# A change to a kernel

A Trainium2 kernel in raw Bass. Each change is traced through the code before it is run; then its result is given, and at the end why.

## The inputs

From the reference program:

~~~python
kernel_name = 'mk_adaln_d1_jaxref_r4_6d898b'
~~~

The reference program's inputs, by name, type and shape:

~~~text
L0_attn_x: float32 [2, 2048, 256]
L0_attn_qkv_w: float32 [768, 256]
L0_attn_qkv_b: float32 [768]
L0_attn_proj_w: float32 [256, 256]
L0_attn_proj_b: float32 [256]
L0_ffn_gate_w: float32 [8, 256]
L0_ffn_gate_b: float32 [8]
L0_ffn_expert_bias: float32 [8]
L0_ffn_w1: float32 [8, 256, 1024]
L0_ffn_b1: float32 [8, 1024]
L0_ffn_w2: float32 [8, 1024, 256]
L0_ffn_b2: float32 [8, 256]
L0_c: float32 [2, 256]
L0_wmod: float32 [256, 1536]
~~~

## The kernel

This version passes the check below. Parts that the changes do not touch are left out, as marked.

~~~python
from contextlib import ExitStack
import numpy as np
import concourse.bass as bass
from concourse import mybir
ALU = mybir.AluOpType
ACT = mybir.ActivationFunctionType
AX = mybir.AxisListType.X
F32 = mybir.dt.float32
F32R = mybir.dt.float32r
I32 = mybir.dt.int32
U32 = mybir.dt.uint32
P = 128
B, N, D = 2, 2048, 256
H, HD = 16, 16
F, E = 1024, 8
T = B * N // P
# ... lines 17 to 34 left out
PIECES = 2
# ... lines 36 to 41 left out
def open_sem(ctx, nc, stage):
    return lambda name: ctx.enter_context(nc.semaphore(f"{stage}_{name}"))
def open_mem(ctx, nc, stage):
    sb = lambda name, shape, dt=F32: ctx.enter_context(nc.sbuf_tensor(f"{stage}_{name}", shape, dt))
    ps = lambda name, shape, dt=F32: ctx.enter_context(nc.psum_tensor(f"{stage}_{name}", shape, dt))
    return sb, ps
def front(nc, g):
# ... lines 49 to 51 left out
    with ExitStack() as ctx:
# ... lines 53 to 83 left out
        first_keys = g.K[1][:].bitcast(F32)
# ... lines 85 to 123 left out
        def _(sp):
            xd = g.x.rearrange("b (t p) d -> p (b t) d", p=P)
            def load_x(i):
                lot = slice(i * T // LOTS, (i + 1) * T // LOTS)
# ... lines 128 to 171 left out
        def _(pool):
            nc.gpsimd.memset(g.ident[:], 0.0).then_inc(set_up, 1)
            pool.wait_ge(set_up, 1)
            nc.gpsimd.affine_select(out=g.ident[:], in_=g.ident[:], compare_op=ALU.not_equal, fill=1.0, base=0,
# ... lines 176 to 189 left out
        def _(act):
# ... lines 191 to 229 left out
            for q in range(ROUND):
# ... lines 231 to 238 left out
                if q == CHUNKS + 1:
                    act.wait_ge(first_keys_in, 96)
                    nc.scalar.copy(g.K[0][:], first_keys).then_inc(high_keys, 1)
# ... lines 242 to 250 left out
        def _(dve):
# ... lines 252 to 260 left out
            def statistics(b, first, last):
                for t in range(first, last):
                    if t % (T // LOTS) == 0:
                        dve.wait_ge(s_x[(b * TB + t) // (T // LOTS)], 16)
# ... lines 265 to 341 left out
            for q in range(ROUND):
# ... lines 343 to 377 left out
                if q == 6:
# ... lines 379 to 383 left out
                    nc.vector.scalar_tensor_tensor(g.K[0][:], g.K[0][:].bitcast(F32), minus[:, 1:2], first_keys,
# ... lines 385 to 389 left out
        def _(pe):
# ... lines 391 to 543 left out
class Statistics:
# ... lines 545 to 551 left out
    def add(self, i, products, source):
        for n in (2 * i, 2 * i + 1):
            self.dve.wait_ge(products, n + 1)
            x = self.g.X[:, 2 * n:2 * n + 2, :]
            self.nc.vector.tensor_add(x, x, source(n)).then_inc(self.g.added, 1)
    def gather(self, i, lot):
        nc, g = self.nc, self.g
        for t in range(CH // P):
            self.dve.wait_ge(g.added, 2 * i + t // 2 + 1)
# ... lines 561 to 592 left out
def attention(nc, g):
# ... lines 594 to 608 left out
    with ExitStack() as ctx:
        sem = open_sem(ctx, nc, "att")
        sb, ps = open_mem(ctx, nc, "att")
        K, QM = g.K, g.QM
# ... lines 613 to 688 left out
        def _(sp):
# ... lines 690 to 792 left out
        def _(pool):
# ... lines 794 to 838 left out
            def split_keys(unit, i):
# ... lines 840 to 843 left out
                nc.gpsimd.tensor_copy(K[i][:], g.KS[:]).then_inc(high_keys, 1)
                pool.wait_ge(high_keys, unit)
                pool.sem_inc(g.tick_pool)
                low_keys(nc, pool, K[i], g.KS, keys_split, 2 * (unit - 1))
# ... lines 848 to 906 left out
        def _(pe):
            def score_pair(s, r, kt, ab):
                if kt == 0 and ab == 0:
                    pe.wait_ge(shifts_placed, 16 * HEADS * (s + 1))
                for hh in range(2):
# ... lines 912 to 914 left out
                    nc.tensor.matmul(PS[score_bank(i)][:], K[r % BODY // CHUNKS][rows, ab, kt * P:(kt + 1) * P],
                                     QE[r % 2][rows, ab, :], start=True, stop=True).then_inc(scores, 1)
            def pair_product(bank, r, it, n):
# ... lines 918 to 923 left out
                for hh in range(2):
                    rows = slice(64 * hh, 64 * hh + ROWS)
                    last = nc.tensor.matmul(PM[bank][:, hh, :], QM[r % 2][rows, ab, qt * P:(qt + 1) * P],
                                            K[u][rows, ab, kc * CH:(kc + 1) * CH], start=True, stop=True)
# ... lines 928 to 957 left out
            def first_projection(m):
# ... lines 959 to 964 left out
                if m % (2 * KD) == 0:
                    pe.wait_ge(first_scaled, t // (CH // P) + 1)
                    if n >= 4:
                        pe.wait_ge(g.added, n - 3)
# ... lines 969 to 1011 left out
        def _(act):
# ... lines 1013 to 1044 left out
        def _(dve):
# ... lines 1046 to 1098 left out
def piece(w, c):
    n = w.shape[1] // PIECES
    return w[:, c * n:(c + 1) * n, :]
def piece(w, c):
    n = w.shape[1] // PIECES
    return w[:, c * n:(c + 1) * n, :]
def tail(nc, g):
# ... lines 1106 to 1109 left out
    RING = 4
    KS = B * N // FT
    with ExitStack() as ctx:
# ... lines 1113 to 1122 left out
        lift = sb("lift", [P, T])
# ... lines 1124 to 1126 left out
        hot = sb("hot", [P, T, E])
# ... lines 1128 to 1132 left out
        slotf = sb("slotf", [P, T])
# ... lines 1134 to 1142 left out
        psy = [ps(f"psy{i}", [P, 2, D]) for i in range(RING)]
# ... lines 1144 to 1150 left out
        products, added, h_ready = g.products, g.added, g.h_ready
# ... lines 1152 to 1171 left out
        def _(sp):
# ... lines 1173 to 1187 left out
            for i in range(LOTS):
                sp.wait_ge(added, 2 * i + 2)
# ... lines 1190 to 1192 left out
            sp.wait_ge(g.scattered, 16 * T)
            sp.dma_start(g.first_rows, g.hs[0:FT, :].rearrange("(s p) d -> p s d", p=P)).then_inc(g.first_rows_in, 16)
        @block.gpsimd
        def _(pool):
# ... lines 1197 to 1202 left out
            nc.gpsimd.affine_select(out=from_here[:], in_=from_here[:], compare_op=ALU.is_ge, fill=0.0, base=0,
# ... lines 1204 to 1207 left out
            for r in range(len(ROUNDS)):
                pool.wait_ge(h_ready, ROUNDS[r][1])
                pool.wait_ge(slots_set, r + 1)
                for t in range(LT * ROUNDS[r][0], LT * ROUNDS[r][1]):
                    nc.gpsimd.indirect_dma_start(g.hs, bass.IndirectOffsetOnAxis(g.slot[:, t:t + 1], 0),
                                                 g.rows_all[:, t * RW:(t + 1) * RW], None).then_inc(g.scattered, 16)
        @block.scalar
        def _(act):
# ... lines 1216 to 1244 left out
            for c in range(PIECES):
# ... lines 1246 to 1254 left out
            for c in range(PIECES):
# ... lines 1256 to 1260 left out
        def _(dve):
# ... lines 1262 to 1309 left out
            def taken(n):
                return psy[n % RING][:]
# ... lines 1312 to 1331 left out
            part.add(7, products, taken)
            part.gather(7, lot(7))
            modulate(6)
            choose(2)
            part.invert(7, lot(7))
            settle(2)
            part.modulated(7)
            choose(3)
            settle(3)
            choose(4)
            settle(4)
            dve.wait_ge(totals, 1)
            first_of = first.rearrange("p (a e k) -> p a e k", a=2, e=E)
            for a in range(2):
                ins = nc.vector.tensor_tensor(more[:, a, :, :], totals_out.unsqueeze(2).to_broadcast([P, E, KS]),
                                              first_of[:, a, :, :], ALU.is_gt)
            then(ins)
            then(nc.vector.reduce_sum(tiles[:], more[:], AX))
            then(nc.vector.tensor_sub(tiles[:, 1, :], tiles[:, 1, :], tiles[:, 0, :]))
            each = tiles[:].rearrange("p a e -> p (a e)")
            then(nc.vector.tensor_tensor_scan(end[:], ones[:, 0:2 * E], each, 0.0, ALU.mult, ALU.add))
            nc.vector.tensor_tensor(past[:, 0, :, :], end[:, 0:2 * E - 1].unsqueeze(1).to_broadcast([P, NT, 2 * E - 1]),
                                    number.unsqueeze(2).to_broadcast([P, NT, 2 * E - 1]), ALU.is_le)
            then(nc.vector.tensor_sub(origin[:], end[:], each))
            then(nc.vector.scalar_tensor_tensor(origin[:], origin[:], -2.0, begin, ALU.mult, ALU.add))
            then(nc.vector.scalar_tensor_tensor(origin[:, E:2 * E], tiles[:, 0, :], 2.0, origin[:, E:2 * E],
                                                ALU.mult, ALU.add))
            then(nc.vector.tensor_sub(leap[:], origin[:, 1:2 * E], origin[:, 0:2 * E - 1]))
            then(nc.vector.tensor_mul(past[:, 1, :, :], past[:, 0, :, :],
                                      leap[:].unsqueeze(1).to_broadcast([P, NT, 2 * E - 1])))
            then(nc.vector.reduce_sum(table[:], past[:], AX))
            then(nc.vector.scalar_tensor_tensor(table[:, 1, :], number, 2.0, table[:, 1, :], ALU.mult, ALU.add))
            then(nc.vector.tensor_scalar(past[:, 0, :, 0], table[:, 0, :], float(E), -float(E), ALU.is_ge, ALU.mult))
            nc.vector.tensor_tensor(g.which[:], table[:, 0, :], past[:, 0, :, 0], ALU.add)
            nc.vector.tensor_copy(g.blk[:], table[:, 1, :]).then_inc(small, 1)
            for c in range(PIECES):
                dve.wait_ge(g.w1_hi, c + 1)
                nc.vector.tensor_tensor(piece(g.w1_part[1], c), piece(g.w1_first, c),
                                        piece(g.w1_part[0], c).bitcast(F32), ALU.subtract).then_inc(g.w1_lo, 1)
        @block.tensor
        def _(pe):
            def project(i, half):
                c, n = i - CHUNKS, 2 * i + half
                pe.wait_ge(g.second_scaled, c + 1)
                if n >= 2 * CHUNKS + RING:
                    pe.wait_ge(added, n - RING + 1)
                for t in range(2):
                    at = 2 * half + t
                    for k in range(KD):
                        last = nc.tensor.matmul(psy[n % RING][:, t, :], heads(g, c)[:, k, at * P:(at + 1) * P],
                                                g.wpg[:, 1, k, :], start=k == 0, stop=k == KD - 1)
                last.then_inc(products, 1)
            def turn(n):
                if n >= 2:
                    pe.wait_ge(turned_copied, n - 1)
                for t in range(2):
                    for c in range(KD):
                        last = nc.tensor.transpose(pst[n % 2][:, t, c, :], g.H2[:, 2 * n + t, c * P:(c + 1) * P],
                                                   g.ident[:])
                last.then_inc(turned, 1)
            def gate(n):
                pe.wait_ge(turned_copied, n + 1)
                r, first_lot = round_of(n // 2)
                if first_lot and n % 2 == 0:
                    pe.wait_ge(logits_taken, r)
                for t in range(2):
                    at = 2 * n + t - LT * ROUNDS[r][0]
                    for c in range(KD):
                        last = nc.tensor.matmul(logits_out[:, at, :], hT[n % 2][:, t, c, :], gw[:, c, :],
                                                start=c == 0, stop=c == KD - 1)
                last.then_inc(logits, 1)
            def rank(r):
                n = size(r)
                h = hot[:, of_round(r), :]
                ranks_out = ranks_all[:, 0:n, :]
                pe.wait_ge(hot_set, r + 1)
                pe.wait_ge(sofar_set, r + 2)
                if r:
                    pe.wait_ge(slots_set, r)
                nc.tensor.matmul(ranks_out, from_here[:], h, start=True, stop=False)
# ... lines 1412 to 1417 stand in the diff
                turn(2 * i + 1)
            def gate_lot(i):
                gate(2 * i)
                gate(2 * i + 1)
            project(4, 0)
            project(4, 1)
            turn_lot(0)
            project(5, 0)
            turn_lot(1)
            project(5, 1)
            pe.wait_ge(s_par, 64)
            pe.wait_ge(s_set, 5)
            gate_lot(0)
            gate_lot(1)
            turn_lot(2)
            project(6, 0)
            project(6, 1)
            turn_lot(3)
            rank(0)
            gate_lot(2)
            gate_lot(3)
            project(7, 0)
# ... lines 1440 to 1458 stand in the diff
    RING = 4
    BY_ACT = HPAIRS - 1
    with ExitStack() as ctx:
        sem = open_sem(ctx, nc, "ffn")
        sb, ps = open_mem(ctx, nc, "ffn")
        raw = [g.rows_all[:, i * KD * F:(i + 1) * KD * F] for i in range(4)]
        w1 = [raw[2 * i].rearrange("p (k f) -> p k f", k=KD) for i in range(2)]
        w2 = [raw[2 * i + 1].rearrange("p (f d) -> p f d", f=KF) for i in range(2)]
        w1_part = [g.w1_part, [g.K[0][:, i, :].rearrange("p (k x) -> p k x", k=KD) for i in range(2)]]
        w2_part = [g.w2_part, [g.K[1][:, i, :].rearrange("p (f d) -> p f d", f=KF) for i in range(2)]]
        b1 = [sb(f"b1_{i}", [P, KF]) for i in range(2)]
        b2 = [sb(f"b2_{i}", [P, D]) for i in range(2)]
        hid = g.KS[:].rearrange("p a n -> p (a n)")[:, 0:KF * FT].rearrange("p (f n) -> p f n", f=KF)
        X = g.X[:].rearrange("p t d -> p (t d)")
        rows = [X[:, i * SUB * RW:(i + 1) * SUB * RW].rearrange("p (s d) -> p s d", s=SUB) for i in range(RING)]
        numbers = [r[:, :, D:D + 1].bitcast(I32) for r in rows]
        token_at = RING * SUB * RW
        tokens = [X[:, token_at + i * SUB * 2 * D:token_at + (i + 1) * SUB * 2 * D].rearrange("p (s d) -> p s d", s=SUB)
                  for i in range(2)]
        hid_part = [sb(f"hid_{part}", [P, KF, FT], F32R) for part in ("hi", "lo")]
        hT = [[g.QM[i][:, part, :].rearrange("p (k n) -> p k n", k=KD) for part in range(2)] for i in range(2)]
        y = [g.QS[:, i, :].rearrange("p (s d) -> p s d", s=SUB) for i in range(2)]
        pst = [ps(f"pst{i}", [P, KD, FT]) for i in range(2)]
        psh = [ps(f"psh{i}", [P, 2, FT]) for i in range(4)]
        psy = [ps(f"psy{i}", [P, SUB, D]) for i in range(2)]
        in_w1 = [sem(f"in_w1_{i}") for i in range(2)]
        in_w2 = [sem(f"in_w2_{i}") for i in range(2)]
        in_b1 = [sem(f"in_b1_{i}") for i in range(2)]
        in_b2 = [sem(f"in_b2_{i}") for i in range(2)]
        in_rows = [g.first_rows_in] + [sem(f"in_rows{i}") for i in range(1, RING)]
        fetched = [sem(f"fetched{i}") for i in range(2)]
        sent = [sem(f"sent{i}") for i in range(2)]
        w1_hi, w2_hi = g.w1_hi, g.w2_hi
        w1_lo, w2_lo = g.w1_lo, sem("w2_lo")
        turned, hT_hi, hT_lo = sem("turned"), sem("hT_hi"), sem("hT_lo")
        layer1, hidden = sem("layer1"), sem("hidden")
        hid_hi, hid_lo = sem("hid_hi"), sem("hid_lo")
        layer2, summed, gated, y_ready = sem("layer2"), sem("summed"), sem("gated"), sem("y_ready")
        block = ctx.enter_context(nc.Block())
        out_rows = g.out.rearrange("b n d -> (b n) d")
        def nth(k):
            return (k + 1) // 2
        def there(k):
            return 0 <= k < NT
        def parts(k):
            return SUB if k < NT - HALVES else 1
        def so_far(k):
            return sum(parts(j) for j in range(k % 2, k + 1, 2))
        def wide(k):
            return slice(0, parts(k) * P)
        @block.sync
        def _(sp):
            for k in range(NT):
                par = k % 2
                at = sp.value_load(g.blk[0:1, k:k + 1], min_val=0, max_val=g.hs.shape[0] // P - SUB)
                e = sp.value_load(g.which[0:1, k:k + 1], min_val=0, max_val=E - 1)
                if k >= RING:
                    sp.wait_ge(sent[par], 16 * so_far(k - RING))
                if k:
                    sp.dma_start(rows[k % RING][:, 0:parts(k), :], g.hs.rearrange("(k p) d -> k p d", p=P)
                                 [bass.ds(at, parts(k))].rearrange("s p d -> p s d")).then_inc(in_rows[k % RING], 16)
                if k >= 1:
                    if k >= 3:
                        sp.wait_ge(w1_lo, PIECES * (k - 1))
                    sp.dma_start(w1[par], g.w1[bass.ds(e, 1)].rearrange("o (k p) f -> p (o k) f", p=P)
                                 ).then_inc(in_w1[par], 16)
                if k >= 2:
                    sp.wait_ge(hidden, HPAIRS * (k - 1))
                sp.dma_start(b1[par][:], g.b1T[bass.ds(e, 1)].rearrange("o p k -> p (o k)")).then_inc(in_b1[par], 16)
                if k >= 1:
                    if k >= 3:
                        sp.wait_ge(w2_lo, PIECES * (k - 1))
                    sp.dma_start(w2[par], g.w2[bass.ds(e, 1)].rearrange("o (k p) d -> p (o k) d", p=P)
                                 ).then_inc(in_w2[par], 16)
                if k >= 2:
                    sp.wait_ge(summed, k - 1)
                sp.dma_start(b2[par][:], g.b2[bass.ds(e, 1)].rearrange("o d -> (o d)").partition_broadcast(P)
                             ).then_inc(in_b2[par], 16)
            for par in range(2):
                sp.wait_ge(sent[par], 16 * so_far(NT - 1 - (NT - 1 - par) % 2))
        @block.gpsimd
        def _(pool):
# ... lines 1541 to 1563 left out
        def _(act):
            def first_weights(k):
                act.wait_ge(in_w1[k % 2], 16 * nth(k))
                for c in range(PIECES):
                    nc.scalar.copy(piece(w1_part[k % 2][0], c), piece(w1[k % 2], c)).then_inc(w1_hi, 1)
            def second_weights(k):
# ... lines 1570 to 1572 left out
                else:
                    act.wait_ge(w1_lo, PIECES)
                    act.wait_ge(w2_lo, PIECES)
                for c in range(PIECES):
# ... lines 1577 to 1602 left out
        def _(dve):
# ... lines 1604 to 1607 left out
            def low_weights(k):
                w = w2[k % 2] if k else g.w2_first
                for c in range(PIECES):
                    dve.wait_ge(w2_hi, PIECES * k + c + 1)
                    nc.vector.tensor_tensor(piece(w2_part[k % 2][1], c), piece(w, c),
                                            piece(w2_part[k % 2][0], c).bitcast(F32), ALU.subtract).then_inc(w2_lo, 1)
            def finish(k):
# ... lines 1615 to 1619 left out
                nc.vector.tensor_add(y[par][:, some, :], psy[par][:, some, :],
# ... lines 1621 to 1627 left out
            def first_low(k, c):
                w = w1[k % 2]
                dve.wait_ge(w1_hi, PIECES * k + c + 1)
                nc.vector.tensor_tensor(piece(w1_part[k % 2][1], c), piece(w, c),
                                        piece(w1_part[k % 2][0], c).bitcast(F32), ALU.subtract).then_inc(w1_lo, 1)
            low_rows(0)
            low_weights(0)
            for k in range(NT):
                if there(k - 1):
                    finish(k - 1)
                for p in range(HPAIRS):
                    two = slice(2 * p, 2 * p + 2)
                    if k and there(k + 1) and p < PIECES:
# ... lines 1641 to 1647 left out
                if there(k + 1):
                    low_rows(k + 1)
                    if k == 0:
                        for c in range(PIECES):
# ... lines 1652 to 1655 left out
        def _(pe):
# ... lines 1657 to 1667 left out
            for k in range(NT):
# ... lines 1669 to 1671 left out
                pe.wait_ge(w1_hi, PIECES * (k + 1))
                pe.wait_ge(w1_lo, PIECES * (k + 1))
# ... lines 1674 to 1683 left out
                pe.wait_ge(w2_hi, PIECES * (k + 1))
                pe.wait_ge(w2_lo, PIECES * (k + 1))
                if k >= 2:
                    pe.wait_ge(summed, k - 1)
                for s in range(parts(k)):
                    for f in range(KF):
                        if s == 0:
                            pe.wait_ge(hid_lo, HPAIRS * k + f // 2 + 1)
                        for a, b in PARTS:
                            last = nc.tensor.matmul(psy[par][:, s, :], hid_part[a][:, f, s * P:(s + 1) * P],
# ... lines 1694 to 1696 left out
def build(nc, ins, consts, out):
# ... lines 1698 to 1712 left out
    with ExitStack() as ctx:
        sb, _ = open_mem(ctx, nc, "all")
        g.ident = sb("ident", [P, P])
        g.X = sb("X", [P, T, D])
        g.mv = sb("mv", [P, T, 2])
        g.sd = sb("sd", [P, 3, T])
        g.rs = sb("rs", [P, T])
        g.mod = sb("mod", [P, B, 4, D])
        g.slot = sb("slot", [P, T], I32)
        g.tick_sp, g.tick_pool, g.tick_act, g.tick_dve = [
            ctx.enter_context(nc.semaphore(n)) for n in "tick_sp tick_pool tick_act tick_dve".split()]
        with ExitStack() as inner:
            g.rows_all = inner.enter_context(nc.sbuf_tensor("H2", [P, T * RW], F32))
            rows_of = g.rows_all[:].rearrange("p (t d) -> p t d", d=RW)
            g.H2, g.row_token = rows_of[:, :, 0:D], rows_of[:, :, D].bitcast(I32)
            g.V = g.rows_all[:, HEADS_AT:HEADS_AT + T * D].rearrange("p (o t e) -> p o t e", o=B * PAIRS, t=TB)
            g.token = inner.enter_context(nc.sbuf_tensor("token", [P, T], F32))
            g.K = [inner.enter_context(nc.sbuf_tensor(f"K{i}", [P, 2, N], F32R)) for i in range(2)]
            g.scales = [k[:].bitcast(F32) for k in g.K]
            g.QM = [inner.enter_context(nc.sbuf_tensor(f"QM{i}", [P, 2, CH], F32R)) for i in range(2)]
# ... lines 1733 to 1738 left out
            isb, _ = open_mem(inner, nc, "keep")
# ... lines 1740 to 1749 left out
            g.second_scaled, g.products, g.added, g.h_ready = [
                isem(n) for n in "second_scaled products added h_ready".split()]
# ... lines 1752 to 1754 left out
            g.w1_first = g.K[1][:, 0, :].bitcast(F32).rearrange("p (k x) -> p k x", k=KD)
            g.w2_first = g.K[1][:, 1, :].bitcast(F32).rearrange("p (f d) -> p f d", f=KF)
# ... lines 1757 to 1759 left out
            g.scattered = isem("scattered")
            g.w1_lo, g.first_rows_in = isem("w1_lo"), isem("first_rows_in")
# ... lines 1762 to 1764 left out
def rope_tables():
# ... lines 1766 to 1768 left out
    return np.ascontiguousarray(np.stack([np.tile(cos.T, (H, 1)), np.tile(sin.T, (H, 1))]))
# ... lines 1770 to 1775 left out
def token_numbers():
    return np.ascontiguousarray(np.arange(B * N).reshape(T, P).T.astype(np.float32))
def kernel(L0_attn_x, L0_attn_qkv_w, L0_attn_qkv_b, L0_attn_proj_w, L0_attn_proj_b, L0_ffn_gate_w, L0_ffn_gate_b,
# ... lines 1779 to 1783 left out
    laid = {
        "x": L0_attn_x, "xT": np.asarray(L0_attn_x).transpose(0, 2, 1),
        "wqkvT": np.asarray(L0_attn_qkv_w)[evens_odds].T, "qkv_b": np.asarray(L0_attn_qkv_b)[evens_odds].reshape(6, P).T,
        "wpT": np.asarray(L0_attn_proj_w).T, "proj_b": L0_attn_proj_b, "gwT": np.asarray(L0_ffn_gate_w).T,
        "gate_b": L0_ffn_gate_b, "expert_bias": L0_ffn_expert_bias, "w1": L0_ffn_w1,
        "b1T": np.asarray(L0_ffn_b1).reshape(E, KF, P).transpose(0, 2, 1), "w2": L0_ffn_w2, "b2": L0_ffn_b2,
        "cT": np.asarray(L0_c).T, "wmod": L0_wmod,
# ... lines 1791 to 1804 left out
~~~

## The check

Each version is built for the chip and then run in the instruction-level simulator with its race detector on. The run must end, and the outputs must be finite and agree with the reference within bounds. A version can fail by a data race, a semaphore race, a deadlock, NaN or inf, wrong values, a read of memory that it has not written, or a refusal by the build. The simulator fills memory that was never written with NaN and refuses most reads of bytes that still belong to an earlier tile. The race detector takes semaphore waits and drains, with what follows from them, as order. Queue order serves between TensorE's matmuls and transposes, except in the row-tile case below; on another engine it does not order a compute instruction's write after an earlier compute instruction's read, whatever the distance. It also counts as data races, when nothing orders them, two engines on one PSUM bank and 32-partition quadrant, reads included; two matmuls from different row tiles of one tiling mode into one bank and quadrant; and two Pool instructions in which different Q7 cores both read or both write the same 16 partitions, the cores being counted from each operand's start partition. A wait on an engine's compute instruction covers its earlier compute instructions. Most reads of SBUF or PSUM bytes last written under another tensor's name are refused, padding included.

## Change 1, to the kernel above

~~~diff
--- before.py
+++ after.py
@@ -1412,6 +1412,9 @@
                 nc.tensor.matmul(ranks_out, ones[:], counted(r).rearrange("p e t -> p t e"), start=False, stop=False)
                 nc.tensor.matmul(ranks_out, ones[:], sofar[:, r:r + 1, :].to_broadcast([P, n, E]),
                                  start=False, stop=True).then_inc(ranks, 1)
+            def fill(times):
+                for _ in range(times):
+                    nc.tensor.matmul(psy[0][:, 0, :], g.K[0][:, 0, 0:P], g.K[0][:, 0, 0:D], start=True, stop=True)
             def turn_lot(i):
                 pe.wait_ge(h_ready, i + 1)
                 turn(2 * i)
@@ -1440,19 +1443,27 @@
             turn_lot(4)
             rank(1)
             project(7, 1)
+            gate_lot(4)
             turn_lot(5)
-            gate_lot(4)
             gate_lot(5)
             turn_lot(6)
+            pe.wait_ge(added, 13)
+            fill(8)
             rank(2)
             gate_lot(6)
+            fill(8)
             turn_lot(7)
             rank(3)
+            fill(4)
             gate_lot(7)
+            fill(10)
             rank(4)
             pe.wait_ge(sofar_set, len(ROUNDS) + 1)
             pe.wait_ge(slots_set, len(ROUNDS))
             nc.tensor.matmul(totals_out, ones[:], sofar[:, len(ROUNDS), :], start=True, stop=True).then_inc(totals, 1)
+            for t in range(T - 7, T):
+                pe.wait_ge(g.scattered, 16 * t)
+                fill(8)
 def experts(nc, g):
     SUB = FT // P
     HPAIRS = KF // 2
~~~

### Trace

1. Hunks.
 - `fill(times)`: repeats a matmul into `psy[0][:, 0, :]` from `g.K[0][:, 0, 0:P]` and `g.K[0][:, 0, 0:D]`, with no increment.
 - `gate_lot(4)` moves ahead of `turn_lot(5)`.
 - `pe.wait_ge(added, 13)` and `fill(8)` go before `rank(2)`; later come `fill(8)`, `fill(4)` and `fill(10)`.
 - A last loop has t = T-7..T-1, with `pe.wait_ge(g.scattered, 16 * t)` and `fill(8)`.

2. Shapes. `g.K[0]` is F32R `[P, 2, N]`, so the stationary operand is 128 by 128 and the moving one 128 by 256, both in SBUF. The output is 256 fp32 in `psy[0]`, whose `[P, 2, D]` is 2048 bytes, one bank. No matmul size rule is broken and no space is added.

3. Does a fill overwrite a live product? `project(i, half)` has n = 2i + half, from 8 to 15. Bank 0 takes n = 8 and 12; bank 3 takes 11 and 15. The last reader of `psy[0]` is `add` for n = 12, `tensor_add(x, x, source(n)).then_inc(self.g.added, 1)`, which brings `added` to 13. The new `pe.wait_ge(added, 13)` precedes the first fill. This closes the read and bank conflict on `psy[0]`. The later n = 13, 14, 15 use banks 1 to 3.

4. Can that wait hang? Products 12 come from `project(6, 0)`, earlier on PE. On DVE the add for lot 6 precedes `part.add(7, products, taken)`. `turn_lot(6)` has also already waited `h_ready` 7, which requires lot 6's result. No cycle appears.

5. The gate move. `gate(8)` waits `turned_copied` 9 and reads `hT[0]`, filled from turn 8, issued in `turn_lot(4)`. `gate(9)` waits for 10, from turn 9, issued there too. If lot 4 begins a round, it waits `logits_taken`, whose value belongs to choices before it; `rank(1)` has already waited `hot_set` 2. `turn(10)` waits `turned_copied` 9, unaffected. The ROUNDS table and the ACT copies are not printed; nothing shown is reversed.

6. Is K[0] written, and stable? Keys are written by `tensor_copy(K[i][:], g.KS[:])` in attention, the entire tensor under this name. `g.scales` aliases it as F32. Uses of that alias are left out, but all `second_scaled` waits precede the fills on PE. Printed tail preloads of weights lie in `g.K[1]`, not `g.K[0]`.

7. Experts write K[0] through `w1_part[1]`, by ACT `first_weights(1)` after `in_w1[1]` reaches 16. That load is issued by SP after its wait for all scatters. A last fill waits only for 16*31, so is the copy ordered after it? The tail's block ends before the experts' block, and the place of the first_weights call is left out. The printed lines establish no missing order with certainty.

8. Stale results: `psy[0]` receives start=True each time and no one reads the fill values. Repeated writes are TensorE to TensorE with the same full row tile, so queue order serves. Values are unaffected.

9. The last loop. T = 4096/128 = 32, so t = 25, 26, ..., 31 and the waits are for 400, 416, ..., 496. Increments come from `indirect_dma_start(...).then_inc(g.scattered, 16)`, 32 of them on one semaphore. Inside a round, the loop over t has no wait between scatters. Do 400 counts mean the first 25 scatters?

10. The Trainium skill says of DMA queues that completion is not ordered by issue, and that two DMAs in flight sharing a semaphore can fill each other's counts. With scatters 24 and 25 in flight, value 400 can be reached with part of scatter 25's 16 increments and scatter 24 incomplete. The same holds at 496 with scatters 30 and 31, both in the final lot's round (a lot is 4 tiles). The round's `h_ready` and `slots_set` waits precede all its scatters and do not separate them.

11. Does any older wait do this? The only printed wait on `g.scattered` is `sp.wait_ge(g.scattered, 16 * T)`, the full total, which every increment must meet. Loads into slots use separate semaphores such as `s_x[...]` and `in_w1[par]`. The new thresholds are the first partial ones on this stream. No data depends on them, yet different increments can satisfy each.

12. Weighing: bank 0, the fill operands and the moved gate close on printed lines, apart from unseen scale and block details. The partial waits on `g.scattered` stay open on every schedule with two scatters in flight, and the expected first failure is a semaphore race there.

Verdict before the run: it fails with a semaphore race (chance of passing: 32 in 100).

### Result

The version failed with a semaphore race.

~~~text
SemaphoreRace: PE (I-22886) waits for semaphore $207 heads_scattered >= 400, which can be met by Pool (I-22079) (incremented it to 16), Pool (I-22082) (incremented it to 32), Pool (I-22085) (incremented it to 48), Pool (I-22088) (incremented it to 64), Pool (I-22091) (incremented it to 80), Pool (I-22094) (incremented it to 96), Pool (I-22097) (incremented it to 112), Pool (I-22100) (incremented it to 128), Pool (I-22105) (incremented it to 144), Pool (I-22108) (incremented it to 160), Pool (I-22111) (incremented it to 176), Pool (I-22114) (incremented it to 192), Pool (I-22117) (incremented it to 208), Pool (I-22120) (incremented it to 224), Pool (I-22123) (incremented it to 240), Pool (I-22126) (incremented it to 256), Pool (I-22131) (incremented it to 272), Pool (I-22134) (incremented it to 288), Pool (I-22137) (incremented it to 304), Pool (I-22140) (incremented it to 320), Pool (I-2
~~~

## Trying a fix

Steps 9 and 10 found it: PE I-22886 is the t = 25 wait, `heads_scattered` >= 400; Pool I-22079 heads the incrementing scatters, and the list is cut. All seven partial thresholds share the slip. Ordered Pool issue counts can pace the fills without serializing the scatters.

~~~diff
--- before.py
+++ after.py
@@ -1212,4 +1212,5 @@
                     nc.gpsimd.indirect_dma_start(g.hs, bass.IndirectOffsetOnAxis(g.slot[:, t:t + 1], 0),
                                                  g.rows_all[:, t * RW:(t + 1) * RW], None).then_inc(g.scattered, 16)
+                    pool.sem_inc(g.scatters_issued)
         @block.scalar
         def _(act):
@@ -1463,5 +1464,5 @@
             nc.tensor.matmul(totals_out, ones[:], sofar[:, len(ROUNDS), :], start=True, stop=True).then_inc(totals, 1)
             for t in range(T - 7, T):
-                pe.wait_ge(g.scattered, 16 * t)
+                pe.wait_ge(g.scatters_issued, t)
                 fill(8)
 def experts(nc, g):
@@ -1770,4 +1771,5 @@
             g.in_w1, g.in_w2, g.w1_hi, g.w2_hi = isem("in_w1"), isem("in_w2"), isem("w1_hi"), isem("w2_hi")
             g.scattered = isem("scattered")
+            g.scatters_issued = isem("scatters_issued")
             g.w1_lo, g.first_rows_in = isem("w1_lo"), isem("first_rows_in")
             g.first_rows = g.X[:].rearrange("p t d -> p (t d)")[:, 0:FT // P * RW].rearrange("p (s d) -> p s d", d=RW)
~~~

Pool raises `scatters_issued` by one after each issue, in program order, so a later increment follows those a wait counted. Thresholds 25 to 31 lie below the 32 increments, and no scatter waits for a fill. SP still waits for all 512 counts of `g.scattered`. One semaphore is added. The fills now follow issue, not landing. The main remaining risk is a hidden data race on `g.K[0]` with left-out code or the experts' writes. Chance of passing: 77 in 100.

The patched version passed the check.

The pass confirms that the ordered issue counts remove the race; it was not run on a chip. The patch cures the fault and gives up pacing by landing: fills now follow Pool's issue of each scatter. The forecast's "no scatter waits for a fill" holds for the last loop's fills. Earlier ones stand on PE before `rank(3)` and `rank(4)`, on which later `slots_set` counts, and so scatters, likely rest.

## Why change 1 failed

A wait for at least a count is sound when each increment that it did not count is ordered after the wait or after the increments that it counted. The DMA page of the Trainium skill gives the ground: engines finish independently, and a shared semaphore's partial count does not tell which transfer landed. Before the change, `sp.wait_ge(g.scattered, 16 * T)` asked for the full total and left no increment uncounted.

On a chip the seven waits only pace fills, whose results nothing printed reads, and the count still reaches 496. Whether the ambiguity alone harms there is unclear: the last fills read `g.K[0]`, which the experts later rewrite, and the ordering lines are partly left out.

The trace in hindsight. The verdict before the run was right. Steps 9 to 11 decided it. Steps 5, 6 and 7 rested on left-out lines (the ROUNDS table, uses of `g.scales`, the place of `first_weights(1)`). The patched version keeps the fills into `psy[0]`, the wait `added` 13 and the moved gate, so the check accepts those together. Step 7's question stayed open behind the message; in the patched version the last fills follow the issue of the scatters, and the check reports no race on `g.K[0]`.

To carry over. When a change adds a wait on a semaphore that several unordered DMAs increment, check that every increment which the threshold does not count is ordered after the wait or after the increments that it counts; otherwise the count names no particular transfer, even if the wait only paces filler work.
